# A change to a kernel

A Trainium2 kernel in raw Bass. Each change is traced through the code before it is run; then its result is given, and at the end why.

## The inputs

From the reference program:

~~~python
kernel_name = 'mk_audio_tower_d1_tok_audfeat1024_r4_93ba7c'
~~~

The reference program's inputs, by name, type and shape:

~~~text
x: float32 [32, 375, 256]
L0_tok_conv_w: float32 [256, 256, 2]
L0_tok_conv_b: float32 [256]
L0_tok_ln_gamma: float32 [256]
L0_tok_ln_beta: float32 [256]
L0_attn_W_q: float32 [256, 256]
L0_attn_W_k: float32 [256, 256]
L0_attn_W_v: float32 [256, 256]
L0_attn_W_o: float32 [256, 256]
L0_attn_W_down_kv: float32 [256, 64]
L0_attn_W_up_k: float32 [64, 256]
L0_attn_W_up_v: float32 [64, 256]
L0_ffn_gate_w: float32 [16, 256]
L0_ffn_Wg: float32 [16, 1024, 256]
L0_ffn_Wu: float32 [16, 1024, 256]
L0_ffn_Wd: float32 [16, 256, 1024]
L0_ffn_Sg: float32 [512, 256]
L0_ffn_Su: float32 [512, 256]
L0_ffn_Sd: float32 [256, 512]
~~~

## The kernel

This version passes the check below. Parts that the changes do not touch are left out, as marked.

~~~python
import numpy as np
import concourse.bass as bass
from concourse import mybir
from contextlib import ExitStack
F32, F16, I32 = mybir.dt.float32, mybir.dt.float16, mybir.dt.int32
ALU = mybir.AluOpType
ACT = mybir.ActivationFunctionType
AX = mybir.AxisListType
B, S, D = 32, 188, 256
HT = S // 2
TILES = 2 * B
T = B * S
NH, HD = 16, 16
E, CAP = 16, 2 * T // 16
FF, SF = 4 * D, 2 * D
DL = 64
ROW = D + E
WSCALE = 64.0
HSCALE = 4.0
EPS = 1e-5
RING = 4
CG = 4
CH = T // 8
NJ = CH // HT
SLOT_A, SLOT_B = 24, 32
SLOT_TILES = 6
GROUP = 4
CHUNK = 2 * S
HP = NH // 2
LEAD = 11
KR = 3 * HD
# ... lines 32 to 37 stand in the diff
C_EPS = C_BIT + 32
C_ROW = C_EPS + 1
C_EPS64 = C_ROW + 1
C_ALL = C_EPS64 + 1
W_CONV, W_Q, W_K, W_V, W_O = 0, 1024, 1536, 2048, 2560
W_GATE = 3072
W_SG = W_GATE + 2 * E
W_SU, W_SD = W_SG + 2 * SF, W_SG + 4 * SF
W_ALL = W_SD + 4 * D
class Chain:
    def __init__(self, eng, sem):
        self.eng, self.sem, self.base, self.n = eng, sem, 0, 0
    def link(self, ins):
        self.mark(ins)
        self.wait()
    def mark(self, ins):
        ins.then_inc(self.sem, 1)
        self.n += 1
    def wait(self):
        self.eng.wait_ge(self.sem, self.base + self.n)
    def enter(self, i, per):
        self.start, self.per, self.n = self.base + self.n, per, 0
        self.base = self.start + i * per
    def leave(self, trips):
        assert self.n == self.per, (self.n, self.per)
        self.base, self.n = self.start + trips * self.per, 0
def build(nc, x_t, conv_w, conv_b, gamma, beta, wq, wk_t, wv_t, wo, w_down, w_up_k, w_up_v, gate, s_g, s_u, s_d,
          e_g, e_u, e_d, const, select, blank, value_rows, out):
    xtab = nc.dram_tensor("token_table", (T, ROW), F32)
    sctab = nc.dram_tensor("score_table", (E, T), F32)
    q_dram, k_dram = ([nc.dram_tensor(f"{n}_halves{i}", (2, 2, 128, S), F16) for i in range(2)] for n in ("q", "k"))
# ... lines 69 to 71 left out
    with ctx:
# ... lines 73 to 76 left out
        PSUM = ctx.enter_context(nc.psum_tensor("psum", [128, 8 * 512], F32))
        bank = [PSUM[:, 512 * i:512 * (i + 1)] for i in range(8)]
# ... lines 79 to 83 left out
        WH = sb("weights_hi", [128, W_ALL], F16)
        WL = sb("weights_lo", [128, W_ALL], F16)
        ARENA = sb("arena", [128, 25000])
        class Place:
            def __init__(self, at=0):
                self.at = at
            def __call__(self, cols, dt=F32):
                words = cols if dt in (F32, I32) else (cols + 1) // 2
                v = ARENA[:, self.at:self.at + words]
                self.at += words
                assert self.at <= 25000, self.at
                return v if dt == F32 else v.bitcast(dt)
        at0 = Place()
        WS = at0(W_ALL)
        WKT, WVT = at0(512), at0(512)
        WDN, WUK, WUV = at0(128), at0(256), at0(256)
        M1 = at0(256)
        fold_end = at0.at
        BIAS, GAM, BET = at0(D), at0(D), at0(D)
        XS = [at0(4 * S) for _ in range(RING)]
        XH = [at0(4 * S, F16) for _ in range(RING)]
        XL = [at0(4 * S, F16) for _ in range(RING)]
        STAT, STATN = [at0(6) for _ in range(CG)], [at0(6) for _ in range(CG)]
        AGGR, MVB = at0(2 * CG).rearrange("p (t n) -> p t n", t=CG), [at0(2 * CG).rearrange("p (t n) -> p t n", t=CG) for _ in range(2)]
        SDB, RSB = [at0(CG) for _ in range(2)], [at0(CG) for _ in range(2)]
        LN = [at0(CG * D) for _ in range(2)]
        BROW, BHI, ONE16 = at0(D, F16), at0(D, F16), at0(HT, F16)
        SD = at0(TILES)
        at2 = Place()
        QD, KD = ([at2(HP * CW, F16) for _ in range(2)] for _ in range(2))
        assert at2.at <= W_ALL
        at2.at = W_ALL
        SEL = at2(HP * CW, F16)
        assert at2.at <= fold_end
        XN = at2(2 * D)
# ... lines 119 to 125 stand in the diff
        OS = at2(4 * S)
        OD, RD, ON = at2(2 * S), at2(2 * S), at2(2 * S)
        SUMS, RS = at2(47), at2(47)
        OTH, OTL = at2(2 * S, F16), at2(2 * S, F16)
        AGGR2 = at2(4)
# ... lines 131 to 136 stand in the diff
        TOKH, TOKL = (v.rearrange("p (c n) -> p c n", c=2) for v in XTOK.values())
        at4 = Place(at3.at)
        ROWS = [at3(2 * GROUP * ROW) for _ in range(2)]
        LMAX, LSUM, LINV = at3(8), at3(8), at3(8)
        LEXP = at3(8 * E)
        SD2 = at3(TILES)
        SCT = [at3(2 * GROUP * HT) for _ in range(2)]
        SC8 = at4(CH)
        HIT = at4(CH)
        BITI, THR, CAND, GAIN, COUNT = at4(32, I32), at4(1, I32), at4(1, I32), at4(1, I32), at4(1)
        search_end = at4.at
        SGEL, SHF = [at4(CHUNK) for _ in range(2)], [at4(CHUNK) for _ in range(RING)]
        SHH = [at4(4 * CHUNK, F16) for _ in range(2)]
        SHL = [at4(4 * CHUNK, F16) for _ in range(2)]
        SOUT = [at4(4 * D) for _ in range(2)]
        at5 = Place()
        QE = 4
        QC = QE * 64
        BO = [at5(SLOT_B * QC, F16) for _ in range(2)]
        assert at5.at <= at4.at
        at5 = Place(search_end)
        ONE, EQ, RANK = at5(CH), at5(CH), at5(CH)
        CGT, CEQ, NEED, LASTC, OFF = at5(1), at5(1), at5(1), at5(1), at5(1)
        SLI, SAI = at5(8 * 128, I32), at5(8 * 128, I32)
        A16, B16, TH16 = (at5(8 * 128, F16) for _ in range(3))
        I32T, ILOW = at5(E * SLOT_A), at5(E * SLOT_A)
        HW = H[:, :, :].rearrange("p t n -> p (t n)")
        AO = [HW[:, i * 24 * QC:(i + 1) * 24 * QC].bitcast(F16) for i in range(2)]
        IDX = sb("slot_tokens", [128, E, SLOT_TILES], I32)
        WEH = [HW[:, i * 3072:(i + 1) * 3072].bitcast(F16) for i in range(2)]
        WEL = [HW[:, 6144 + i * 3072:6144 + (i + 1) * 3072].bitcast(F16) for i in range(2)]
# ... lines 168 to 170 left out
        XG = [at6(SLOT_TILES * ROW) for _ in range(2)]
        XGH, XGL = at6(2 * CAP, F16), at6(2 * CAP, F16)
        HEH, HEL = at6(8 * CAP, F16), at6(8 * CAP, F16)
        EGEL, EHF = [at6(CHUNK) for _ in range(2)], [at6(CHUNK) for _ in range(RING)]
        IDXG, IDXS = [at6(SLOT_TILES, I32) for _ in range(2)], [at6(SLOT_TILES, I32) for _ in range(2)]
        WT = [at6(SLOT_TILES) for _ in range(2)]
# ... lines 177 to 197 left out
        mt_done, mth_ready, mt_ready = sem("max_turned"), sem("max_hi_ready"), sem("max_lo_ready")
# ... lines 199 to 208 left out
        blanks_in = sem("blanks_in")
        WBK = bank[4:6]
        SB = [bank[0][:, 0:S], bank[0][:, S:2 * S], bank[1][:, 0:S]]
        TB = [PSUM[:, 1024 * (i + 1) + 512 - 2 * S:1024 * (i + 1) + 512 + S] for i in range(2)]
        OB, MB, WB = bank[6][:, 0:S], bank[6][:, S:S + HS], bank[7]
# ... lines 214 to 218 left out
        def ahead(b, par, j, lag):
            return b + (j + lag) // HP, (par + (j + lag) // HP) % 2, (j + lag) % HP
# ... lines 221 to 280 left out
        @block.sync
        def _(sp):
            sp.dma_start(C[:, :], const).then_inc(const_in, 16)
            for dst, src in ((WKT, wk_t), (WVT, wv_t), (WDN, w_down)):
                sp.dma_start(dst.rearrange("p (c n) -> p c n", c=2), src.rearrange("(c p) n -> p c n", p=128)).then_inc(fold_in, 16)
            sp.dma_start(WUK[0:DL, :], w_up_k).then_inc(fold_in, 16)
            sp.dma_start(WUV[0:DL, :], w_up_v).then_inc(fold_in, 16)
            sp.dma_start(WS[:, W_CONV:W_Q].rearrange("p (c n) -> p c n", c=4), conv_w.rearrange("(c p) n -> p c n", p=128)).then_inc(conv_w_in, 16)
            for dst, src in ((BIAS, conv_b), (GAM, gamma), (BET, beta)):
                sp.dma_start(dst, src.rearrange("(a n) -> a n", a=1).broadcast_to((128, D))).then_inc(bias_in, 16)
            for j in range(RING):
                sp.dma_start(XS[j], x_t[j, :, :]).then_inc(x_in[j], 16)
            for o, src, c in ((W_Q, wq, 2), (W_O, wo, 2)):
                sp.dma_start(WS[:, o:o + 512].rearrange("p (c n) -> p c n", c=c), src.rearrange("(c p) n -> p c n", p=128)).then_inc(weights_in, 16)
            sp.dma_start(WS[:, W_GATE:W_SG].rearrange("p (c n) -> p c n", c=2), gate.rearrange("(c p) n -> p c n", p=128)).then_inc(weights_in, 16)
            for o, src, c in ((W_SG, s_g, 2), (W_SU, s_u, 2), (W_SD, s_d, 4)):
                sp.dma_start(WS[:, o:o + 1024].rearrange("p (c n) -> p c n", c=c), src.rearrange("(c p) n -> p c n", p=128)).then_inc(weights_in, 16)
            def load_x(i):
                for j in range(RING):
                    sp.wait_ge(xl_ready, RING * i + j - RING + 1)
                    sp.dma_start(XS[j], x_t[RING * i + j, :, :]).then_inc(x_in[j], 16)
            with sp.Fori(1, 4) as i:
                load_x(i)
            sp.wait_ge(lo_done, 4)
            sp.wait_ge(fold_copied, 2)
            sp.dma_start(SEL, select).then_inc(blanks_in, 16)
            for par in range(2):
                sp.dma_start(MT[par], blank[:, 0:S]).then_inc(blanks_in, 16)
            for i in range(4, B // RING):
                load_x(i)
                for par in range(2):
# ... lines 312 to 324 stand in the diff
                            dst = dense[par][p:p + HD, :].rearrange("p (a n) -> p a n", n=S)
                        sp.dma_start(dst, rows(dram[par], h2, lows[r])).then_inc(landed[par], 16)
            def spread_halves(b, par):
                c = b + 2
                if valid(c):
# ... lines 330 to 336 stand in the diff
                    read(None, KX, k_dram, (0, 0, 1), par, s_in)
                if valid(b + 1):
                    at_least(sp, st_done, HP * b)
                    hold(sp)
                    read(None, QX, q_dram, (0, 1, 0), 1 - par, st_in)
                c = b - 1
                if valid(c):
                    sp.wait_ge(sums_inverse, c + 1)
                    hold(sp)
                    sp.dma_start(r_dram[:, :].rearrange("h (q n) -> (h q) n", q=4), RS[0:64, :]).then_inc(rs_out, 16)
                if valid(b + 1):
                    read(KD, None, k_dram, (0, 0, 1), 1 - par, st_in)
                c = b - 1
                if valid(c):
                    sp.wait_ge(rs_out, 16 * c + 16)
                    at_least(sp, on_ready, c)
                    hold(sp)
                    heads = r_dram[:, :].rearrange("(j g) n -> g j n", g=4)
                    for g in range(4):
                        sp.dma_start(RD[64 * (g % 2):64 * (g % 2) + 64, g // 2 * S:(g // 2 + 1) * S],
                                     heads[g].unsqueeze(1).broadcast_to((4, HD, S))).then_inc(rd_in, 16)
                c = b + 3
                if valid(c):
                    if not isinstance(c, int) or c >= 2:
                        sp.wait_ge(st_in[1 - par], 96 * c - 96 * (1 - par))
                        hold(sp)
                    sp.wait_ge(ql_ready, c + 1)
                    sp.dma_start(q_dram[1 - par][:, :, :, :].rearrange("l c p n -> p (l c) n"), QS.rearrange("p (m n) -> p m n", m=4)).then_inc(q_out, 16)
            batches(sp, spread_halves)
            meet(sp)
            def group(g, par):
# ... lines 368 to 400 left out
        def _(pool):
# ... lines 402 to 424 left out
            def heads_out(c):
                if valid(c):
                    pool.wait_ge(os_ready, 4 * c + 4)
                    hold(pool)
                    nc.gpsimd.dma_start(SUMS[0:64, :], OS[HD:128:32, :].rearrange("j (g q n) -> j g q n", g=4, q=4)).then_inc(sums_in, 16)
                    nc.gpsimd.dma_start(o_dram[:, :, :].rearrange("g p n -> p g n"), OS.rearrange("p (g n) -> p g n", g=4)).then_inc(o_out, 16)
            def dense_heads(c):
                if valid(c):
# ... lines 433 to 436 left out
                    for i in range(2):
                        nc.gpsimd.dma_start(OD[:, i * S:(i + 1) * S], heads[8 * i:8 * i + 8, 0:HD, :]).then_inc(od_in, 16)
# ... lines 439 to 514 left out
        def _(act):
            def copy(dst, src, scale=1.0):
                return nc.scalar.activation(dst, src, ACT.Copy, scale=scale)
            act.wait_ge(m1_done, 1)
            copy(M1[0:DL, :], bank[0][0:DL, 0:256]).then_inc(m1_copied, 1)
            for i in range(2):
                act.wait_ge(fold_done, i + 1)
                copy(WS[:, W_K + 512 * i:W_K + 512 * (i + 1)], bank[2 + i][:, :]).then_inc(fold_copied, 1)
            act.wait_ge(half_added, 4)
            copy(WH[:, W_CONV:W_Q], WS[:, W_CONV:W_Q], WSCALE).then_inc(hi_done, 1)
            act.wait_ge(bias_in, 16 * 3)
            act.wait_ge(rows_set, 2)
            copy(BROW[0:1, :], BIAS[0:1, :], WSCALE)
            copy(BHI[32:33, :], BIAS[32:33, :], WSCALE).then_inc(hi_done, 1)
            def high_input(b, j):
# ... lines 530 to 532 left out
                copy(XH[j], XS[j]).then_inc(xh_ready, 1)
            def conv_group(g, par, age):
# ... lines 535 to 543 left out
                if age == 0:
                    act.wait_ge(weights_in, 16 * 6)
                    copy(WH[:, W_Q:W_GATE], WS[:, W_Q:W_GATE], WSCALE).then_inc(hi_done, 1)
                if age == 1:
                    copy(WH[:, W_GATE:], WS[:, W_GATE:], WSCALE).then_inc(hi_done, 1)
            for j in range(RING):
                high_input(j, j)
            act.wait_ge(fold_copied, 2)
            conv_groups(act, conv_group)
            act.wait_ge(rstd_done, 1)
            nc.scalar.activation(SD[0:HT, :], MV[0:HT, :, 1], ACT.Sqrt, bias=C[0:HT, C_EPS:C_EPS + 1]).then_inc(sd2_done, 1)
            meet(act)
            def exponential(b, par, j):
                c, cpar, i = ahead(b, par, j, -1)
                if valid(c):
                    act.wait_ge(shifted, HP * c + i + 1)
                    at_least(act, weighed, 4 * b + (j - 3) // 2)
                    nc.scalar.activation(PT[i % RING], TB[i % 2], ACT.Exp).then_inc(exp_done, 1)
            def evacuate(full, c, done, ready):
                if valid(c):
                    act.wait_ge(done, c + 1)
                    copy(full, WB[:, 0:2 * S]).then_inc(ready, 1)
            def high(hi, full, c, in_place, ready, stored=None):
                if valid(c):
                    act.wait_ge(in_place, c + 1)
                    if stored is not None:
                        at_least(act, stored, 16 * c)
                    copy(hi, full).then_inc(ready, 1)
            def evacuate_values(c):
                if valid(c):
                    act.wait_ge(v_done, c + 1)
                    copy(VF[:, 0:D], WB[:, 0:D], 1.0 / WSCALE)
                    copy(VF[0:TAIL, D:2 * D], WB[0:TAIL, D:2 * D], 1.0 / WSCALE).then_inc(vf_ready, 1)
            def values(c, par):
                if not valid(c):
# ... lines 579 to 585 stand in the diff
                    dst = V[par][p0:p0 + n, :].rearrange("p (t a w) -> p t a w", t=3, w=32)[:, t, :, 0:HD]
                    last = copy(dst, src)
                last.then_inc(v_ready, 1)
# ... lines 589 to 595 stand in the diff
                if valid(c):
                    act.wait_ge(weighed, 4 * c + g + 1)
                    if j == 6 and valid(c + 1):
                        act.wait_ge(mt_done, c + 2)
                    if g == 0:
                        at_least(act, o_out, 16 * c)
                        at_least(act, sums_in, 16 * c)
                    copy(OS[:, g * S:(g + 1) * S], OB).then_inc(os_ready, 1)
            def high_out(c):
                if valid(c):
                    act.wait_ge(on_ready, c + 1)
                    at_least(act, y_done, c)
                    copy(OTH, ON).then_inc(oth_ready, 1)
            def batch(b, par):
                for j in range(HP):
                    if j == 1:
                        evacuate_values(b + 1)
                    elif j == 2:
                        evacuate(XF, b + 3, xt_done, xf_ready)
                    elif j == 5:
                        evacuate(QF, b + 3, q_done, qf_ready)
                    elif j == 7:
                        evacuate(KF, b + 3, k_done, kf_ready)
                    if j % 2 == 0:
                        keep_heads(b, j)
                    if j == 6:
                        high_max(b + 1, 1 - par)
                    exponential(b, par, j)
                    if j == 0:
                        high_out(b - 2)
                    elif j == 2:
                        high(XTH[1 - par], XF, b + 3, xf_ready, xth_ready)
# ... lines 628 to 636 left out
            def group(g, par):
                for j in range(GROUP):
                    act.wait_ge(rt_done, GROUP * g + j + 1)
                    hold(act)
                    copy(TOKH[:, :, bass.ts(GROUP * g + j, S)], WBK[j % 2][:, 0:2 * S].rearrange("p (c n) -> p c n", c=2)).then_inc(rth_ready, 1)
# ... lines 642 to 645 left out
                for i in range(2):
                    last = copy(SCT[par][0:E, i * 376:(i + 1) * 376], bank[6 + i][0:E, 0:376])
# ... lines 648 to 650 left out
            def chunk(k, par):
                for m in range(5):
# ... lines 653 to 656 left out
                    if m > 0:
                        act.wait_ge(hf_ready, 4 * k + m + 2)
                        copy(SHH[par][:, (m - 1) * CHUNK:m * CHUNK], SHF[m - 1]).then_inc(hh_ready, 1)
            pairs(act, KS, chunk)
            meet(act)
            for q in range(E // QE):
                rows = AO[q % 2][0:HT, SLOT_A * QC:2 * SLOT_A * QC]
                act.wait_ge(hot_ready, q + 1)
                copy(rows, rows, C[0:HT, C_ROW:C_ROW + 1]).then_inc(hot_row, 1)
            meet(act)
            def high_weights(e, i, h, par):
                act.wait_ge(w_in[i], 16 * e + 16)
                c = slice((2 * i + h) * 1024, (2 * i + h + 1) * 1024)
                copy(WEH[par][:, c], WST[:, c], WSCALE).then_inc(wh_ready[i], 1)
            def high_tokens(e):
                for i in range(4):
                    act.wait_ge(xgt_done, 4 * e + i + 1)
                    c, t0, n = i % 2, 512 * (i // 2), (512, CAP - 512)[i // 2]
                    copy(XGH[:, c * CAP + t0:c * CAP + t0 + n], bank[6 + c][:, 0:n]).then_inc(xgh_ready, 1)
            def expert(e, par, first, last):
                for s in range(17):
# ... lines 678 to 681 left out
                    if s > 0:
                        n, m = (s - 1) // 8, (s - 1) % 8
                        act.wait_ge(ehf_ready, 16 * e + s + 2)
                        copy(HEH[:, m * CAP + n * CHUNK:m * CAP + (n + 1) * CHUNK], EHF[(s - 1) % RING]).then_inc(ehh_ready, 1)
# ... lines 686 to 696 left out
        def _(dve):
# ... lines 698 to 750 left out
                if age == 1:
                    low_weights(W_GATE, W_ALL, 4)
                if age >= 2:
                    of_normal(g - 2)
            conv_group(0, 0, 0)
            conv_group(1, 1, 1)
            with dve.Fori(0, B // 4 - 1) as i:
                conv_chain.enter(i, 4 * CG)
                ln_chain.enter(i, 4 * CG + 2)
                conv_group(2 * i + 2, 0, 2)
                conv_group(2 * i + 3, 1, 2)
            conv_chain.leave(B // 4 - 1)
            ln_chain.leave(B // 4 - 1)
            for g in (B // 2 - 2, B // 2 - 1):
                of_normal(g)
            ln_chain.wait()
            dve.sem_inc(rstd_done, 1)
            dve.wait_ge(sd2_done, 1)
            nc.vector.reciprocal(RSTD[0:HT, :, 0], SD[0:HT, :]).then_inc(rstd_done, 1)
            meet(dve)
            def x_norm(c):
                if not valid(c):
                    return
                if not isinstance(c, int) or c >= 1:
                    dve.wait_ge(xt_done, c)
                hold(dve)
                for qt in range(2):
                    t = 2 * c + qt
                    last = nc.vector.tensor_scalar(XN[0:HT, qt * D:(qt + 1) * D], H[0:HT, t, :], MV[0:HT, t, 0:1],
                                                   RSTD[0:HT, t, :], ALU.subtract, ALU.mult)
                last.then_inc(xn_ready, 1)
# ... lines 782 to 789 stand in the diff
                if valid(c):
                    dve.wait_ge(sums_in, 16 * c + 16)
                    at_least(dve, rs_out, 16 * c)
                    nc.vector.reciprocal(RS[0:64, :], SUMS[0:64, :]).then_inc(sums_inverse, 1)
            def add_out(c):
                if valid(c):
                    dve.wait_ge(y_done, c + 1)
                    hold(dve)
                    both = H[0:HT, bass.ts(c, 2), :].rearrange("p t n -> p (t n)")
                    nc.vector.scalar_tensor_tensor(both, WB[0:HT, :], 1.0 / WSCALE, both, ALU.mult, ALU.add).then_inc(y_added, 1)
            def row_stats(c, qt):
                if valid(c):
                    dve.wait_ge(y_added, c + 1)
                    hold(dve)
                    nc.vector.bn_stats(STAT2[qt][0:HT, :], H[0:HT, 2 * c + qt, :]).then_inc(dve2, 1)
            def row_moments(c):
                if valid(c):
                    dve.wait_ge(dve2, 5 * c + 2)
                    hold(dve)
                    for qt in range(2):
                        nc.vector.bn_aggr(AGGR2[0:HT, 2 * qt:2 * qt + 2], STAT2[qt][0:HT, :]).then_inc(dve2, 1)
            def keep_moments(c):
                if valid(c):
                    dve.wait_ge(dve2, 5 * c + 4)
                    hold(dve)
                    nc.vector.tensor_copy(MV[0:HT, bass.ts(c, 2), :], hsplit(AGGR2[0:HT, :])).then_inc(dve2, 1)
            def row_max(b, par, j):
                c, cpar, i = ahead(b, par, j, LEAD)
                if valid(c):
                    dve.wait_ge(s_done, HP * c + i + 1)
                    hold(dve)
                    for t in range(3):
                        last = nc.vector.tensor_tensor_reduce(
                            out=SC[t], in0=SB[t], in1=C[:, C_DECAY + t * S:C_DECAY + (t + 1) * S], scale=1.0, scalar=-3e38,
                            op0=ALU.mult, op1=ALU.max, accum_out=MAX[cpar][:, t * HP + i:t * HP + i + 1])
                    last.then_inc(scaled, 1)
            def times_decay(b, j):
                if valid(b):
                    dve.wait_ge(st_done, HP * b + j + 1)
                    nc.vector.tensor_tensor(TB[j % 2], TB[j % 2], C[:, C_DECAY:C_DECAY + 3 * S], ALU.mult).then_inc(multiplied, 1)
            def batch(b, par):
                for j in range(HP):
# ... lines 832 to 855 left out
            def group(g, par):
# ... lines 857 to 864 left out
                for j in range(GROUP):
                    dve.wait_ge(rth_ready, GROUP * g + j + 1)
                    at = bass.ts(GROUP * g + j, S)
                    nc.vector.tensor_tensor(TOKL[:, :, at], WBK[j % 2][:, 0:2 * S].rearrange("p (c n) -> p c n", c=2),
                                            TOKH[:, :, at], ALU.subtract).then_inc(rtl_ready, 1)
# ... lines 870 to 993 left out
            def low_tokens(e, par, steps):
# ... lines 995 to 1001 left out
                rows = XG[par].rearrange("p (m n) -> p m n", n=ROW)[:, :, bass.ds(D + e, 1)]
                nc.vector.tensor_scalar(WT[par].unsqueeze(2), rows, 1.0 / (WSCALE * HSCALE), None, ALU.mult).then_inc(wt_ready, 1)
# ... lines 1004 to 1028 left out
        def _(pe):
            mm = nc.tensor.matmul
            pe.wait_ge(summed, 1)
            for c in range(2):
                last = mm(bank[0][0:DL, 0:256], WDN[:, c * DL:(c + 1) * DL], WKT[:, c * 256:(c + 1) * 256], start=c == 0, stop=c == 1)
            last.then_inc(m1_done, 1)
            pe.wait_ge(m1_copied, 1)
            for i, w_ in enumerate((WUK, WUV)):
                for c in range(2):
                    last = mm(bank[2 + i][:, c * 256:(c + 1) * 256], M1[0:DL, c * 128:(c + 1) * 128], w_[0:DL, :], start=True, stop=True)
                last.then_inc(fold_done, 1)
            pe.wait_ge(fold_copied, 2)
            pe.wait_ge(lo_done, 2)
            with pe.Fori(0, B // 4) as i:
                for par in range(2):
                    for j in range(2):
                        pe.wait_ge(xl_ready, 4 * i + 2 * par + j + 1)
                        xh, xl = XH[2 * par + j], XL[2 * par + j]
                        for qt in range(2):
                            t = 2 * j + qt
                            pe.wait_ge(gam_done, 2 * CG * i + CG * par + t + 1)
                            to = bank[CG * par + t][0:HT, 0:D]
                            mm(to, ONE16, BROW, start=True, stop=False)
                            n = 0
                            for c in range(4):
                                w = slice(W_CONV + c * D, W_CONV + (c + 1) * D)
                                x = slice(c * S + qt * HT, c * S + (qt + 1) * HT)
                                for a, w_ in split3(xh[:, x], xl[:, x], WH[:, w], WL[:, w]):
                                    last = mm(to, a, w_, start=False, stop=n == 11)
                                    n += 1
                            last.then_inc(conv_done, 1)
            meet(pe)
            def scores(b, par, j):
                c, cpar, i = ahead(b, par, j, LEAD)
                if valid(c):
# ... lines 1064 to 1071 stand in the diff
                c, cpar, i = ahead(b, par, j, -1)
                if valid(c):
# ... lines 1074 to 1083 stand in the diff
                if valid(b):
# ... lines 1085 to 1093 stand in the diff
                if j % 2 == 0 or not valid(c):
                    return
                g = i // 2
                if g == 0:
                    pe.wait_ge(v_ready, c + 1)
                at_least(pe, os_ready, 4 * c + g)
                if j == 7 and valid(c + 1):
                    pe.wait_ge(mt_ready, c + 2)
                pe.wait_ge(exp_done, HP * c + i + 2)
                for n in range(2):
                    for k in range(4):
                        a, h2 = i + k // 2, k % 2
                        t, p0, rows = ((0, 0, 128), (2, 0, 128))[h2] if n == 0 else (1, 64 * h2, 64)
                        v = (t * HP + a) * 32
                        last = mm(OB[32 * k:32 * k + 32, :], V[cpar][p0:p0 + rows, v:v + 32], PT[a % RING][p0:p0 + rows, t * S:(t + 1) * S],
                                  start=n == 0, stop=n == 1)
                last.then_inc(weighed, 1)
            def project(c, par, w0, done):
                for g in range(2):
                    n = 0
                    for k in range(2):
                        w = slice(w0 + k * D + g * 128, w0 + k * D + (g + 1) * 128)
                        x = slice(k * S, (k + 1) * S)
                        for w_, a in split3(WH[:, w], WL[:, w], XTH[par][:, x], XTL[par][:, x]):
                            last = mm(WB[:, g * S:(g + 1) * S], w_, a, start=n == 0, stop=n == 5)
                            n += 1
                last.then_inc(done, 1)
            def project_values(c, par):
                for t, rows in ((0, 128), (1, TAIL)):
                    n = 0
                    for k in range(2):
                        w = slice(W_V + k * D, W_V + (k + 1) * D)
                        x = slice(k * S + t * 128, k * S + t * 128 + rows)
                        for a, w_ in split3(XTH[par][:, x], XTL[par][:, x], WH[:, w], WL[:, w]):
                            last = mm(WB[0:rows, t * D:(t + 1) * D], a, w_, start=n == 0, stop=n == 5)
                            n += 1
                last.then_inc(v_done, 1)
            def job(b, par, j):
# ... lines 1132 to 1136 left out
                    if valid(b + 1):
                        pe.wait_ge(vf_ready, b + 2)
                    else:
                        at_least(pe, kf_ready, b + 3)
                    pe.wait_ge(xn_ready, b + 4)
                    for k in range(2):
                        for qt in range(2):
                            x = qt * D + k * 128
                            last = nc.tensor.transpose(WB[:, k * S + qt * HT:k * S + (qt + 1) * HT], XN[0:HT, x:x + 128], ident[0:HT, 0:HT])
                    last.then_inc(xt_done, 1)
                if j == 2 and valid(b - 2):
                    if valid(b + 3):
                        pe.wait_ge(xf_ready, b + 4)
                    elif valid(b + 1):
                        pe.wait_ge(vf_ready, b + 2)
                    else:
                        pe.wait_ge(y_added, b - 2)
                    pe.wait_ge(otl_ready, b - 1)
                    for qt in range(2):
                        n = 0
                        for k in range(2):
                            w = slice(W_O + k * D, W_O + (k + 1) * D)
                            x = slice(k * S + qt * HT, k * S + (qt + 1) * HT)
                            for a, w_ in split3(OTH[:, x], OTL[:, x], WH[:, w], WL[:, w]):
                                last = mm(WB[0:HT, qt * D:(qt + 1) * D], a, w_, start=n == 0, stop=n == 5)
                                n += 1
                    last.then_inc(y_done, 1)
                if j == 4 and valid(b + 3):
                    pe.wait_ge(xtl_ready, b + 4)
                    at_least(pe, y_added, b - 1)
# ... lines 1167 to 1173 stand in the diff
                if j == 6 and valid(b + 3):
                    pe.wait_ge(qf_ready, b + 4)
                    project(b + 3, 1 - par, W_K, k_done)
            def batch(b, par):
                for j in range(HP):
                    scores(b, par, j)
                    take_max(b, par, j)
                    turned_scores(b, par, j)
                    weigh(b, par, j)
                    job(b, par, j)
            batches(pe, batch)
            meet(pe)
            def logits(b, j, par):
                pe.wait_ge(rtl_ready, b + 3)
                hold(pe)
                for qt in range(2):
                    at = bass.ds(b * S + qt * HT, HT)
                    n = 0
                    for c in range(2):
                        w = slice(W_GATE + c * E, W_GATE + (c + 1) * E)
                        for a, w_ in split3(TOKH[:, c, at], TOKL[:, c, at], WH[:, w], WL[:, w]):
                            last = mm(bank[2 + par][0:HT, (2 * j + qt) * E:(2 * j + qt + 1) * E], a, w_, start=n == 0, stop=n == 5)
                            n += 1
                return last
            def group(g, par):
                for j in range(GROUP + 1):
                    if j < GROUP:
                        b = GROUP * g + j
                        pe.wait_ge(row_ready, b + 1)
                        pe.wait_ge(rtl_ready, b + 1)
# ... lines 1204 to 1217 left out
            def down(k, par):
                for i in range(2):
# ... lines 1220 to 1222 left out
                    for u in range(2):
                        n = 0
                        for c in range(4):
                            w = slice(W_SD + c * D, W_SD + (c + 1) * D)
                            x = slice(c * CHUNK + (2 * i + u) * HT, c * CHUNK + (2 * i + u + 1) * HT)
                            for a, w_ in split3(SHH[par][:, x], SHL[par][:, x], WH[:, w], WL[:, w]):
                                last = mm(bank[4 + i][0:HT, u * D:(u + 1) * D], a, w_, start=n == 0, stop=n == 11)
                                n += 1
                    last.then_inc(down_done, 1)
            def chunk(k, par, first):
                for m in range(4):
                    pe.wait_ge(hf_ready, 4 * k + m + 1)
                    hold(pe)
                    for i, w0 in enumerate((W_SG, W_SU)):
                        n = 0
                        for c in range(2):
                            w = slice(w0 + c * SF + m * 128, w0 + c * SF + (m + 1) * 128)
                            for w_, a in split3(WH[:, w], WL[:, w], TOKH[:, c, token_columns(k)], TOKL[:, c, token_columns(k)]):
                                last = mm(bank[2 * (m % 2) + i][:, 0:CHUNK], w_, a, start=n == 0, stop=n == 5)
                                n += 1
                    last.then_inc(gu_done, 1)
                    if m % 2 == 1:
                        pe.wait_ge(count_ready, 2 * k + m // 2 + 1)
                        mm(bank[7][:, 0:1], C[:, C_ONES:C_ONES + 128], COUNT, start=True, stop=True).then_inc(total_done, 1)
# ... lines 1247 to 1258 left out
            mm(bank[0][:, 0:1], C[:, C_ONES:C_ONES + 128], CGT, start=True, stop=True)
            mm(bank[1][:, 0:1], C[:, C_LOW:C_LOW + 128], CEQ, start=True, stop=True).then_inc(gt_total, 1)
            pe.wait_ge(slots, 9)
            mm(bank[2][:, 0:1], C[:, C_LOW:C_LOW + 128], LASTC, start=True, stop=True).then_inc(offs_done, 1)
# ... lines 1263 to 1266 left out
            for q in range(E // QE):
# ... lines 1268 to 1271 left out
                for ei in range(QE):
                    e = QE * q + ei
                    n = 0
                    for j in range(NJ):
                        for c in range(8):
                            col = j * 8 * QE + ei * 8 + c
                            last = mm(bank[e // 8][0:SLOT_B, (e % 8) * 2 * SLOT_A:(e % 8 + 1) * 2 * SLOT_A],
# ... lines 1279 to 1295 left out
            def expert(e, par, first, last_):
# ... lines 1297 to 1299 left out
                for n_ in range(2):
                    for m in range(8):
# ... lines 1302 to 1305 left out
                        for i in range(2):
                            n = 0
                            for c in range(2):
                                w = slice(i * 2048 + c * FF + m * 128, i * 2048 + c * FF + (m + 1) * 128)
                                x = slice(c * CAP + n_ * CHUNK, c * CAP + (n_ + 1) * CHUNK)
                                for w_, a in split3(WEH[par][:, w], WEL[par][:, w], XGH[:, x], XGL[:, x]):
                                    last = mm(bank[2 * (s % 2) + i][:, 0:CHUNK], w_, a, start=n == 0, stop=n == 5)
# ... lines 1313 to 1317 left out
                for m in range(SLOT_TILES):
                    rows = slot_rows(m)
# ... lines 1320 to 1323 left out
                    n = 0
                    for k in range(8):
                        x = slice(k * CAP + m * 128, k * CAP + m * 128 + rows)
                        w = slice(2 * 2048 + k * D, 2 * 2048 + (k + 1) * D)
                        for a, w_ in split3(HEH[:, x], HEL[:, x], WEH[par][:, w], WEL[par][:, w]):
                            last = mm(bank[down_bank[m]][0:rows, 0:D], a, w_, start=n == 0, stop=n == 23)
                            n += 1
                    last.then_inc(edown_done, 1)
                    if m == 1 and not last_:
                        token_transposes(e + 1, 1 - par, (2, 3))
            token_transposes(0, 0, range(4))
            experts_loop(pe, expert)
            meet(pe)
def constants():
    c = np.zeros((128, C_ALL), np.float32)
    p = np.arange(128)
    c[:, C_ID:C_ID + 128] = np.eye(128)
    c[:, C_ONES:C_ONES + 128] = p[:, None] // 8 == p[None] // 8
    c[:, C_LOW:C_LOW + 128] = (p[:, None] // 8 == p[None] // 8) & (p[:, None] < p[None])
    pos = np.arange(S)
    for t in range(3):
        at = t * 128 + p
        decay = np.exp(-0.01 * np.abs(at[:, None] % HS - pos[None])) / 16 / WSCALE ** 2
        c[:, C_DECAY + t * S:C_DECAY + (t + 1) * S] = np.where(at[:, None] % HS < S, decay, 0.0)
    c[:, C_TOK:C_TOK + 64] = (np.arange(8)[None] * NJ + np.arange(NJ)[:, None]).reshape(64)
    c[:, C_ROW] = p
    c[:, C_BIT:C_BIT + 32] = 2.0 ** np.maximum(29 - np.arange(32), 0)
    c[:, C_EPS] = EPS
    c[:, C_EPS64] = EPS * WSCALE ** 2
    return c
# ... lines 1354 to 1360 stand in the diff
            "value_rows": value_rows.reshape(128, 3 * HP * 32)}
def kernel(x, L0_tok_conv_w, L0_tok_conv_b, L0_tok_ln_gamma, L0_tok_ln_beta, L0_attn_W_q, L0_attn_W_k, L0_attn_W_v,
           L0_attn_W_o, L0_attn_W_down_kv, L0_attn_W_up_k, L0_attn_W_up_v, L0_ffn_gate_w, L0_ffn_Wg, L0_ffn_Wu,
           L0_ffn_Wd, L0_ffn_Sg, L0_ffn_Su, L0_ffn_Sd):
    import concourse.bacc as bacc
    from concourse.bass_utils import run_bass_kernel_spmd
    a = np.asarray
    xp = np.pad(a(x), ((0, 0), (0, 1), (0, 0))).reshape(B, S, 4, 128).transpose(0, 3, 2, 1).reshape(B, 128, 4 * S)
    def experts(w, n):
        w = a(w)
        return w.reshape(E, w.shape[1], n, 128).transpose(0, 3, 2, 1).reshape(E, 128, n * w.shape[1])
    data = {
        "x_t": xp, "conv_w": a(L0_tok_conv_w).transpose(2, 1, 0).reshape(2 * D, D), "conv_b": L0_tok_conv_b,
        "gamma": L0_tok_ln_gamma, "beta": L0_tok_ln_beta, "wq": a(L0_attn_W_q), "wk_t": a(L0_attn_W_k).T,
        "wv_t": a(L0_attn_W_v).T, "wo": a(L0_attn_W_o), "w_down": L0_attn_W_down_kv, "w_up_k": a(L0_attn_W_up_k),
        "w_up_v": L0_attn_W_up_v, "gate": a(L0_ffn_gate_w).T, "s_g": a(L0_ffn_Sg).T, "s_u": a(L0_ffn_Su).T,
        "s_d": a(L0_ffn_Sd).T, "e_g": experts(L0_ffn_Wg, 2), "e_u": experts(L0_ffn_Wu, 2),
        "e_d": experts(L0_ffn_Wd, 8), "const": constants(), **score_tables(),
    }
    nc = bacc.Bacc("TRN2", target_bir_lowering=False, num_devices=1)
    data = {k: np.ascontiguousarray(a(v)) for k, v in data.items()}
    args = {k: nc.dram_tensor(k, v.shape, mybir.dt.from_np(v.dtype), kind="ExternalInput").ap() for k, v in data.items()}
    out = nc.dram_tensor("out", (T, D), F32, kind="ExternalOutput").ap()
    build(nc, **args, out=out)
    r = run_bass_kernel_spmd(nc, [data], core_ids=[0])
    return r.results[0]["out"].reshape(B, S, D)
~~~

## The check

Each version is built for the chip and then run in the instruction-level simulator with its race detector on. The run must end, and the outputs must be finite and agree with the reference within bounds. A version can fail by a data race, a semaphore race, a deadlock, NaN or inf, wrong values, a read of memory that it has not written, or a refusal by the build. The simulator fills memory that was never written with NaN and refuses most reads of bytes that still belong to an earlier tile. The race detector takes semaphore waits and drains, with what follows from them, as order. Queue order serves between TensorE's matmuls and transposes, except in the row-tile case below; on another engine it does not order a compute instruction's write after an earlier compute instruction's read, whatever the distance. It also counts as data races, when nothing orders them, two engines on one PSUM bank and 32-partition quadrant, reads included; two matmuls from different row tiles of one tiling mode into one bank and quadrant; and two Pool instructions in which different Q7 cores both read or both write the same 16 partitions, the cores being counted from each operand's start partition. A wait on an engine's compute instruction covers its earlier compute instructions. Most reads of SBUF or PSUM bytes last written under another tensor's name are refused, padding included.

## Change 1, to the kernel above

~~~diff
--- before.py
+++ after.py
@@ -32,6 +32,7 @@
 CW = 3 * 128
 HS = CW // 2
 TAIL = S - 128
+ROWS_OF = ((0, 0, KR), (2, 64, 64 + KR), (1, 0, 64 + KR))
 C_ID, C_ONES, C_LOW, C_DECAY = 0, 128, 256, 384
 C_TOK = C_DECAY + 3 * S
 C_BIT = C_TOK + 64
@@ -119,7 +120,6 @@
         XTH, XTL = ([at2(2 * S, F16) for _ in range(2)] for _ in range(2))
         XF, QF, KF, VF = at2(2 * S), at2(2 * S), at2(2 * S), at2(2 * D)
         QS, KS2 = at2(4 * S, F16), at2(4 * S, F16)
-        QX, KX = ([at2(HP * S, F16) for _ in range(2)] for _ in range(2))
         MAX = [at2(3 * HP) for _ in range(2)]
         SC = [at2(S) for _ in range(3)]
         PT = [at2(3 * S) for _ in range(RING)]
@@ -131,6 +131,7 @@
         STAT2 = [at2(6) for _ in range(2)]
         at2.at = max(at2.at, at0.at)
         MT = [at2(S, F16) for _ in range(2)]
+        QX, KX = ([at2(HP * S, F16) for _ in range(2)] for _ in range(2))
         V = [at2(3 * HP * 32) for _ in range(2)]
         at3 = Place()
         XTOK = {"hi": at3(2 * T, F16), "lo": at3(2 * T, F16)}
@@ -312,13 +313,16 @@
                     v = (*QD, *KD, *V)[2 * (i - 4) + par] if i < 7 else None
                     if v is not None:
                         sp.dma_start(v, value_rows if i == 6 else blank).then_inc(blanks_in, 16)
+                if i == 7:
+                    for v in (*QX, *KX):
+                        sp.dma_start(v[KR:64, :], blank[0:64 - KR, 0:HP * S]).then_inc(blanks_in, 16)
             meet(sp)
             def rows(dram, h2, low):
                 return dram[low, :, :, :].rearrange("c (a h d) n -> h d (c a) n", h=2, d=HD)[h2]
             def read(blocks, dense, dram, lows, par, landed):
                 for h2 in range(2):
                     for r in range(3):
-                        p = h2 * KR + r * HD
+                        p = 64 * h2 + r * HD
                         if blocks is not None:
                             dst = blocks[par][p:p + HD, :].rearrange("p (a n) -> p a n", n=CW)[:, :, h2 * HS:h2 * HS + S]
                         else:
@@ -330,7 +334,7 @@
                     sp.wait_ge(kl_ready, c + 1)
                     sp.dma_start(k_dram[par][:, :, :, :].rearrange("l c p n -> p (l c) n"), KS2.rearrange("p (m n) -> p m n", m=4)).then_inc(k_out, 16)
                     if isinstance(c, int) and c < 2:
-                        sp.wait_ge(blanks_in, 16 * 9)
+                        sp.wait_ge(blanks_in, 16 * 13)
                     sp.wait_ge(q_out, 16 * c + 16)
                     read(QD, None, q_dram, (0, 1, 0), par, s_in)
                     sp.wait_ge(k_out, 16 * c + 16)
@@ -579,7 +583,7 @@
                     return
                 act.wait_ge(vf_ready, c + 1)
                 if isinstance(c, int) and c < 2:
-                    act.wait_ge(blanks_in, 16 * 9)
+                    act.wait_ge(blanks_in, 16 * 13)
                 at_least(act, weighed, 4 * c - 4)
                 for t, p0, n, q0, at, h2 in ((0, 0, 128, 0, 0, 0), (1, 64, 64, 0, 0, 1), (2, 0, 64, 64, 0, 1), (1, 0, TAIL, 0, D, 0), (2, 64, TAIL, 0, D, 1)):
                     src = VF[q0:q0 + n, at:at + D].rearrange("p (a h d) -> p a h d", h=2, d=HD)[:, :, h2, :]
@@ -589,7 +593,7 @@
             def high_max(c, par):
                 if valid(c):
                     act.wait_ge(mt_done, c + 1)
-                    for p in (0, 32):
+                    for p in (0, 64):
                         copy(MT[par][p:p + HP, :], MB[p:p + HP, 0:S], -1.0 / 16).then_inc(mth_ready, 1)
             def keep_heads(b, j):
                 c, g = (b, (j - 4) // 2) if j >= 4 else (b - 1, (j + 4) // 2)
@@ -782,8 +786,8 @@
             def low_max(c, par):
                 if valid(c):
                     dve.wait_ge(mth_ready, 2 * c + 2)
-                    for p in (0, 32):
-                        last = nc.vector.scalar_tensor_tensor(MT[par][64 + p:64 + p + HP, :], MB[p:p + HP, 0:S], -1.0 / 16, MT[par][p:p + HP, :],
+                    for p in (0, 64):
+                        last = nc.vector.scalar_tensor_tensor(MT[par][32 + p:32 + p + HP, :], MB[p:p + HP, 0:S], -1.0 / 16, MT[par][p:p + HP, :],
                                                               ALU.mult, ALU.subtract)
                     last.then_inc(mt_ready, 1)
             def invert(c):
@@ -1064,8 +1068,8 @@
                     if i == 0:
                         pe.wait_ge(s_in[cpar], 96 * c + 192 - 96 * cpar)
                     at_least(pe, scaled, HP * c + i)
-                    for t in range(3):
-                        last = mm(SB[t], QD[cpar][0:2 * KR, i * CW + t * 128:i * CW + (t + 1) * 128], KX[cpar][0:2 * KR, i * S:(i + 1) * S],
+                    for t, p0, p1 in ROWS_OF:
+                        last = mm(SB[t], QD[cpar][p0:p1, i * CW + t * 128:i * CW + (t + 1) * 128], KX[cpar][p0:p1, i * S:(i + 1) * S],
                                   start=True, stop=True)
                     last.then_inc(s_done, 1)
             def take_max(b, par, j):
@@ -1074,10 +1078,10 @@
                     if i == 0:
                         pe.wait_ge(mt_ready, c + 1)
                         if isinstance(c, int) and c == 0:
-                            pe.wait_ge(blanks_in, 16 * 9)
+                            pe.wait_ge(blanks_in, 16 * 13)
                     pe.wait_ge(multiplied, HP * c + i + 1)
-                    for t in range(3):
-                        last = mm(TB[i % 2][:, t * S:(t + 1) * S], SEL[:, i * CW + t * 128:i * CW + (t + 1) * 128], MT[cpar],
+                    for t, p0, p1 in ((0, 0, 64), (2, 64, 128), (1, 0, 128)):
+                        last = mm(TB[i % 2][:, t * S:(t + 1) * S], SEL[p0:p1, i * CW + t * 128:i * CW + (t + 1) * 128], MT[cpar][p0:p1, :],
                                   start=False, stop=True, skip_group_check=True)
                     last.then_inc(shifted, 1)
             def turned_scores(b, par, j):
@@ -1085,9 +1089,9 @@
                     if j == 0:
                         pe.wait_ge(st_in[par], 96 * b + 192 - 96 * par)
                     at_least(pe, exp_done, HP * b + j - 1)
-                    for t in range(3):
-                        last = mm(TB[j % 2][:, t * S:(t + 1) * S], KD[par][0:2 * KR, j * CW + t * 128:j * CW + (t + 1) * 128],
-                                  QX[par][0:2 * KR, j * S:(j + 1) * S], start=t != 1, stop=False, skip_group_check=True)
+                    for t, p0, p1 in ROWS_OF:
+                        last = mm(TB[j % 2][:, t * S:(t + 1) * S], KD[par][p0:p1, j * CW + t * 128:j * CW + (t + 1) * 128],
+                                  QX[par][p0:p1, j * S:(j + 1) * S], start=t != 1, stop=False, skip_group_check=True)
                     last.then_inc(st_done, 1)
             def weigh(b, par, j):
                 c, cpar, i = ahead(b, par, j, -3)
@@ -1167,7 +1171,7 @@
                     project(b + 3, 1 - par, W_Q, q_done)
                 if j == 5 and valid(b + 1):
                     pe.wait_ge(scaled, HP * b + 2 * HP)
-                    for t, p0, rows, to, at in ((0, 0, 128, 0, 0), (1, 0, 64, 0, 128), (1, 64, 64, 32, 0), (2, 0, 128, 32, 64)):
+                    for t, p0, rows, to, at in ((0, 0, 128, 0, 0), (1, 0, 64, 0, 128), (1, 64, 64, 64, 0), (2, 0, 128, 64, 64)):
                         last = mm(MB[to:to + HP, at:at + rows], MAX[1 - par][p0:p0 + rows, t * HP:(t + 1) * HP],
                                   ident[p0:p0 + rows, p0:p0 + rows], start=True, stop=True)
                     last.then_inc(mt_done, 1)
@@ -1354,7 +1358,7 @@
 def score_tables():
     p, row = np.arange(128), np.arange(CW)
     inside = row % HS < S
-    select = (p[:, None, None] % 32 == np.arange(HP)[None, :, None]) & (p[:, None, None] // 32 % 2 == row // HS) & inside
+    select = (p[:, None, None] % 32 == np.arange(HP)[None, :, None]) & (p[:, None, None] // 64 == row // HS) & inside
     value_rows = np.zeros((128, 3, HP, 32), np.float32)
     value_rows[:, :, :, HD] = inside.reshape(3, 128).T[:, :, None]
     return {"select": (16.0 * select).astype(np.float16).reshape(128, HP * CW), "blank": np.zeros((128, HP * CW), np.float16),
~~~

### Trace

1. The diff, hunk by hunk.
 - `ROWS_OF` is new: (tile, first row, end row) = (0,0,48), (2,64,112), (1,0,112).
 - `QX, KX` leave the middle of `at2` and come after `at2.at = max(at2.at, at0.at)`, behind `MT`.
 - SP at `i == 7`: four DMAs of `blank` into rows 48:64 of `QX`, `KX`, on `blanks_in`.
 - `read`: the second half of the rows starts at 64 instead of 48.
 - Three `blanks_in` waits go from 9 to 13 DMAs (SP, ACT, PE).
 - `high_max`: `MB` and `MT` rows 0 and 64. `low_max`: writes rows 32 and 96.
 - `scores`, `take_max`, `turned_scores`: tile order 0, 2, 1 with row subsets.
 - Max transposes: the second half goes to `MB[64:72]`.
 - `select`: half chosen by `p // 64`.

2. Space. `W_ALL` = 6176, `fold_end` = 8096. The `at0` chain: +768 = 8864, `XS` 11872, `XH`/`XL` 14880, statistics to 14968, `LN` 17016, `BROW`, `BHI`, `ONE16` 17319, `SD` 17383. The `at2` chain without `QX`/`KX`: `SEL` 7712, reset to 6176 only at its start, `XN` 8224, turned tokens 8976, `XF..VF` 10616, `QS`/`KS2` 11368, `MAX` 11416, `SC` 11980, `PT` 14236, `OS` 14988, `OD`/`RD`/`ON` 16116, sums 16210, `OTH`/`OTL` 16586, the rest 16602. The max is 17383; `MT` ends at 17571, `QX`/`KX` at 20579, `V` at 22115, below 25000. The new place lies above everything the convolution uses, so the early blank DMA touches no live convolution buffer.

3. Blank counts. `SEL` gives 1, `MT` 2, and i = 4, 5, 6 give 2 each: 9. `B // RING` is 8, so i = 7 is the last trip and adds 4: 13. The source `blank[0:16, 0:1504]` lies inside (128, 3072), and both sides are F16. Every wait names the total 208, so partial completions of several DMAs cannot satisfy it.

4. Are rows 48:64 written before tile 1 reads `p0:p1` = 0:112? SP waits for 208 before its first `read(QD, ...)` at c = 0, and the DMAs that `s_in` and `st_in` count are issued afterwards. PE's waits on those therefore cover the blanks. `QD` and `KD` are blanked over all 128 rows, so rows 48:64 contribute 0 × 0. Rows 112:128 are never read. The reads write rows 0:48 and 64:112, disjoint from the blanked strip. No NaN enters here.

5. Values of the scores. `HS` is 192; half 0 sits in columns 0:188, half 1 in 192:380. Tile 0 (columns 0:128) holds only half 0, so rows 0:48 suffice. Tile 2 (256:384) holds only half 1, rows 64:112. Tile 1 (128:256) holds both, rows 0:112. Both operands of each matmul share the row range, starting at partition 0 or 64, legal positions.

6. Values of the maxima. `high_max` writes hi into 0:8 and 64:72; `low_max` writes 32:40 and 96:104 from `MB` at the same p minus `MT` at p. One input is PSUM and one SBUF, which is legal. `select` takes `p % 32 == i` and `p // 64 == half`, so rows 0:64 carry hi and lo of half 0, and rows 64:128 those of half 1. Tile 1 takes all rows. The remaining `MT` rows are zero from the blanks.

7. Accumulation bits. `TB[0]` covers columns 1160:1724: tiles 0 and 1 end bank 2, tile 2 begins bank 3. The order is now 0 (start), 2 (start), 1 (no start). Tile 0 clears bank 2 over all quadrants because M is 128, so tile 1 overwrites; tile 2 clears only bank 3. The Trainium skill's PSUM page says that `first_mm` clears the whole bank of the quadrants written, which agrees. `take_max` then adds to set bits.

8. Row tiles in the score banks. Tile 0 runs in rows 0:64 into bank 0 (or 2, 4); tile 2 in rows 64:128 into bank 1 (or 3, 5); tile 1 is full height. `take_max` keeps the same pairing. Do two half-height matmuls from different row tiles meet in one bank? Bank 2 sees row tile 0 and full height only, bank 3 row tile 64 only. The last instruction that signals is full height, and the skill's TensorE page has matmuls complete in program order.

9. Bank 6. `weigh` sends half-height row tile 0 to quadrants 0 and 2, and row tile 64 to 1 and 3 (`64 * h2`, `32 * k`). The old transposes sent row tile 64 to quadrant 1. The new one, (1,64,64,64,0), sends it to quadrant 2. At j = 5 `weigh` (i = 2) is issued just before; the `scaled` wait concerns DVE on batch b+1 and does not order that weighing. Is this a clash of row tiles 0 and 64? Both are 64-row with 32-column outputs, so they are of one mode. Between them stands the t = 0 transpose with 128 rows, another tiling mode that overlaps both row ranges. Queue order holds from the weighing to it and from it to the half-height pair, so the pair is separated by a mode change. This is the thinnest order in the change, since that full-height matmul writes quadrant 0, not 2.

10. The way back. At j = 7 `weigh` waits `mt_ready` at c + 2, after ACT and DVE have read `MB`, so the quadrant 2 transpose is complete. ACT at j = 6 waits `mt_done` before reading `OB`, and copies `MB` afterwards on its own queue. DVE waits for both `mth_ready` increments, 2c + 2. No two engines meet on quadrant 2.

11. Weighing. Space, blanks, values and accumulation all close by count. The riskiest new access is the row-64 transpose into `MB[64:72]` after the weighing from row 0; the line that closes it is the full-height entry `(0, 0, 128, 0, 0)` that comes first in that loop. If the race detector did not take that as order, the result would be a data race on bank 6. The forecast is a pass, with that doubt.

Verdict before the run: it passes the check (chance of passing: 66 in 100).

### Result

The version failed with a data race.

~~~text
PsumBankConflict: PSUM bank conflict (core 0): PE WRITE(psum) and the earlier PE WRITE(psum) both use PSUM bank 6, partitions 64-95, and nothing orders them: the earlier instruction is PE instruction #1065 and engine PE is only synchronized with PE instructions through #1037. PSUM collision: two Tensor Engine matmuls from different row tiles (stationary operands at SBUF partitions 0 and 64, tiling mode 64x32) write the same PSUM bank quadrant (partitions 64-95 and 64-71) without ordering. The PE array runs different row tiles of one tiling mode concurrently; on trn2 this is NRT error 1004 (PSUM_COLLISION) at 4 or more fp32 columns per matmul and silently wrong sums at 1-2 columns.
Prior Instruction I-6279 :  PE Matmult out=[dt.float32@psum_set+265216:[[4096, 32], [1, 188]]] in=[dt.float32@arena_set+13860:[[25000, 64], [1, 188]], dt.float32@arena_set+20931:[[25000, 64], [1, 32]]] start_tensor_calc=False stop_tensor_calc=True tile_size=(64, 32) tile_position=(0, 64) 
Current Instruction I-6284 :  PE Matmult out=[dt.float32@psum_set+265404:[[4096, 8], [1, 64]]] in=[dt.float32@constants_set+67072:[[1047, 64], [1, 64]], dt.float32@arena_set+1611400:[[25000, 64], [1, 8]]] start_tensor_calc=True stop_tensor_calc=True tile_size=(64, 32) tile_position=(64, 64) 
~~~

## Trying a fix

Step 9 found this pair: I-6279 is the weighing matmul at tile (0, 64), I-6284 the entry `(1, 64, 64, 64, 0)` at (64, 64). The full-height entry before it supplies no order that this check counts. The output belongs in quadrant 3, where `weigh` already uses row tile 64.

~~~diff
--- before.py
+++ after.py
@@ -594,5 +594,5 @@
                 if valid(c):
                     act.wait_ge(mt_done, c + 1)
-                    for p in (0, 64):
+                    for p in (0, 96):
                         copy(MT[par][p:p + HP, :], MB[p:p + HP, 0:S], -1.0 / 16).then_inc(mth_ready, 1)
             def keep_heads(b, j):
@@ -787,6 +787,6 @@
                 if valid(c):
                     dve.wait_ge(mth_ready, 2 * c + 2)
-                    for p in (0, 64):
-                        last = nc.vector.scalar_tensor_tensor(MT[par][32 + p:32 + p + HP, :], MB[p:p + HP, 0:S], -1.0 / 16, MT[par][p:p + HP, :],
+                    for p, q in ((0, 32), (96, 64)):
+                        last = nc.vector.scalar_tensor_tensor(MT[par][q:q + HP, :], MB[p:p + HP, 0:S], -1.0 / 16, MT[par][p:p + HP, :],
                                                               ALU.mult, ALU.subtract)
                     last.then_inc(mt_ready, 1)
@@ -1172,5 +1172,5 @@
                 if j == 5 and valid(b + 1):
                     pe.wait_ge(scaled, HP * b + 2 * HP)
-                    for t, p0, rows, to, at in ((0, 0, 128, 0, 0), (1, 0, 64, 0, 128), (1, 64, 64, 64, 0), (2, 0, 128, 64, 64)):
+                    for t, p0, rows, to, at in ((0, 0, 128, 0, 0), (1, 0, 64, 0, 128), (1, 64, 64, 96, 0), (2, 0, 128, 96, 64)):
                         last = mm(MB[to:to + HP, at:at + rows], MAX[1 - par][p0:p0 + rows, t * HP:(t + 1) * HP],
                                   ident[p0:p0 + rows, p0:p0 + rows], start=True, stop=True)
~~~

In quadrant 3 both half-height writers use row tile 64, in quadrant 0 both use row tile 0. `MT` holds the high part at 96:104 and the low part at 64:72; `select` takes both for the second half by `p // 64` and `p % 32`, so the sum is unchanged. No wait count or space moves. The new start partition 96 is a small risk; a later fault hidden by the first is the larger one. Chance of passing: 88 in 100.

The patched version passed the check.

The run confirms that no order is missing in quadrant 3 and that values still agree; the patched version was not run on a chip. The patch cures the fault: both half-height writers there share row tile 64. It gives up nothing of the change and adds no wait. A wait on `weighed` for `4 * b + 2` before the transposes, where batch b exists, is another place to mend, untested.

## Why change 1 failed

The rule comes from the check: queue order does not serve between two TensorE instructions in the row-tile case. Two of them from different row tiles of one tiling mode into one bank and quadrant therefore need a wait. The `scaled` wait gives none, for it does not cover this weighing.

Before the change this transpose went to `MB[32:40]`, where `weigh` uses `V` rows 64:128 or all 128. The Trainium skill's PSUM page reports error 1004, measured for writes from different row tiles of one tiling mode into one bank and quadrant at 4 or more columns, though this exact sequence, with a full-height matmul between them, was not run.

The trace in hindsight. Step 9 had the exact pair and then closed it wrongly. It assumed that the full-height entry `(0, 0, 128, 0, 0)` between them gives order by a "mode change". The check's own text says queue order serves "except in the row-tile case below", and makes no exception for an instruction in between.

Setting `32 * k` and `64 * h2` beside `to` and `p0` shows that quadrants 1 and 3 agree on row tile 64 and quadrant 2 does not.

Step 11 repeated the false closure, while rightly naming this access as the riskiest. The message bears out step 2's places for `PT` and `V`: 13860 is tile 1 of `PT[3]`, and 20931 lies in `V[0]`.

To carry over. When a matmul's output moves to another PSUM quadrant, list the row tile of every other matmul that writes that bank and quadrant, and ask for a wait between different row tiles of one tiling mode. A full-height matmul issued between them did not count as order in this check.
